# A change to a kernel

A Trainium2 kernel in raw Bass. Each change is traced through the code before it is run; then its result is given, and at the end why.

## The inputs

The reference program's inputs, by name, type and shape:

~~~text
dense_ctx: float32 [512, 16]
ids: int32 [512, 50]
tbl_0: float32 [1250, 300]
tbl_1: float32 [12500, 300]
tbl_2: float32 [1250, 300]
tbl_3: float32 [1250, 300]
tbl_4: float32 [1000, 300]
tbl_5: float32 [1000, 300]
tbl_6: float32 [1250, 300]
tbl_7: float32 [12500, 300]
tbl_8: float32 [12500, 300]
tbl_9: float32 [1250, 300]
tbl_10: float32 [1000, 300]
tbl_11: float32 [1250, 300]
tbl_12: float32 [12500, 300]
tbl_13: float32 [1000, 300]
tbl_14: float32 [1250, 300]
tbl_15: float32 [1250, 300]
tbl_16: float32 [1250, 300]
tbl_17: float32 [1250, 300]
tbl_18: float32 [1250, 300]
tbl_19: float32 [12500, 300]
tbl_20: float32 [1000, 300]
tbl_21: float32 [1000, 300]
tbl_22: float32 [1250, 300]
tbl_23: float32 [1250, 300]
tbl_24: float32 [1000, 300]
tbl_25: float32 [1000, 300]
tbl_26: float32 [1250, 300]
tbl_27: float32 [12500, 300]
tbl_28: float32 [1250, 300]
tbl_29: float32 [1000, 300]
tbl_30: float32 [1000, 300]
tbl_31: float32 [1000, 300]
tbl_32: float32 [1000, 300]
tbl_33: float32 [1000, 300]
tbl_34: float32 [1250, 300]
tbl_35: float32 [1000, 300]
tbl_36: float32 [1000, 300]
tbl_37: float32 [1250, 300]
tbl_38: float32 [1000, 300]
tbl_39: float32 [1250, 300]
tbl_40: float32 [1000, 300]
tbl_41: float32 [1000, 300]
tbl_42: float32 [1000, 300]
tbl_43: float32 [1250, 300]
tbl_44: float32 [1250, 300]
tbl_45: float32 [1250, 300]
tbl_46: float32 [1000, 300]
tbl_47: float32 [1000, 300]
tbl_48: float32 [1000, 300]
tbl_49: float32 [1000, 300]
r_label_embedding: float32 [512, 200, 300]
W_top1: float32 [216, 512]
b_top1: float32 [512]
W_top2: float32 [512, 256]
b_top2: float32 [256]
W_top3: float32 [256, 1]
L0_rec_w1: float32 [300, 8]
L0_rec_b1: float32 [8]
L0_rec_w2: float32 [8, 1]
L0_rec_w3: float32 [300, 8]
L0_rec_b3: float32 [8]
L0_rec_w4: float32 [8, 1]
L0_rec_w5: float32 [600, 300]
L0_rec_b5: float32 [300]
L0_rec_w6: float32 [300, 300]
L0_rec_b6: float32 [300]
L0_rec_w7: float32 [44850, 300]
L0_rec_b7: float32 [300]
L0_rec_w8: float32 [600, 300]
L0_rec_b8: float32 [300]
L0_rec_v: float32 [300, 4]
~~~

## The kernel

This version passes the check below.

~~~python
from contextlib import ExitStack
import numpy as np
import concourse.bass as bass
from concourse import mybir
F32 = mybir.dt.float32
I32 = mybir.dt.int32
ALU = mybir.AluOpType
ACT = mybir.ActivationFunctionType
AX = mybir.AxisListType
P = 128
B, F, E, K = 512, 50, 300, 200
T = 8
C = 4
BT = B // P
EC, ECH = 3, E // 3
CTX, H1, H2 = 16, 512, 256
KZ = K // 2
PAD = float(np.float32(-2 ** 32 + 1))
PAIRS = E * (E - 1) // 2
DG, TP = 5, 125
MIX = 2 * TP
MR = (E - MIX) // 2
TR = 2 + 2 * DG
ROUNDS = E // 2 // DG
HD = E + E // 2
REP = HD - MIX + 1
ROWS = HD + REP * DG
assert MR * DG == TP and ROUNDS * DG * 2 == E
HALVES = 2 * ROUNDS
JOIN, ALONE = 34, 38
VISITS = ([(u, 0, 1) for u in range(JOIN)] + [(u, 0, 2) for u in range(JOIN, HALVES)] + [(u, 1, 3) for u in range(JOIN)]
          + [(u, 2, 3) for u in range(JOIN, ALONE)] + [(u, 2, 4) for u in range(ALONE, HALVES)]
          + [(u, 3, 4) for u in range(ALONE)])
TH = TR // 2
RAWS = 4
CR = 8
WIDE = 3 * P
def visit_tiles(u):
    return TH - (u == HALVES - 1)
TILES = [(v, k) for v, (u, _, _) in enumerate(VISITS) for k in range(visit_tiles(u))]
ENDS = np.cumsum([visit_tiles(u) for u, _, _ in VISITS]).tolist()
BEGUN = np.concatenate([[0], np.cumsum([VISITS[v][2] - VISITS[v][1] for v, _ in TILES])])
FIRST_VISIT = [min(v for v, (_, lo, hi) in enumerate(VISITS) if lo <= t < hi) for t in range(BT)]
DONE = [max(x for x, (v, _) in enumerate(TILES) if VISITS[v][1] <= t < VISITS[v][2]) for t in range(BT)]
def later(x, n):
    return int(np.searchsorted(BEGUN, BEGUN[min(x, len(TILES))] + n))
GB = 64
FP = F // 2
GN = 5
NB = FP // GN
GROUPS = B // GB
SLOTS = 60
BATCHES = SLOTS // GN
EW = E + 2
STS = 2
LK = 10
LC = K // LK
CHUNKS = BT * LC
SBUFS, TBUFS = 8, 11
MORE = 56
BIG = (1, 7, 8, 12, 19, 27)
ORDER = BIG + tuple(f for f in range(F) if f not in BIG)
def block(k):
    if DG <= k < DG + 2:
        return k - DG, None
    return (2, k) if k < DG else (3, (k - 1 - DG) % DG)
FIRST_PART = [0] * DG + [1, 2] + [3] * (DG - 1) + [4]
def pair_order():
    p = np.arange(TP)
    blocks = [block(k) for k in range(TR)]
    row = np.stack([MIX + MR * n + p // DG if n < 2 else TP * (n - 2) + p for n, _ in blocks])
    shift = np.stack([p % DG if n < 2 else 0 * p + a for n, a in blocks])
    step = DG * (1 + np.arange(ROUNDS))[:, None, None]
    i, j, n = (row + shift) + 0 * step, row + step, row + 0 * step
    there = (step - shift < E // 2) | (n < TP) | (n >= E - (E // 2 - TP))
    return i % E, j % E, there
def label_slot(c):
    if c < MORE:
        return c % SBUFS, c // SBUFS + 1
    n, turn = (c - MORE) % TBUFS, (c - MORE) // TBUFS + 1
    return n, turn + (MORE // SBUFS if n < SBUFS else 0)
def chunk_before(c):
    mine = label_slot(c)[0]
    earlier = [n for n in range(c) if label_slot(n)[0] == mine]
    return earlier[-1] if earlier else None
def pool_rows(c):
    return 3 if c < MORE or c % 2 else 4
AHEAD = 2
VECTOR, TENSOR = {}, {}
def place_attention():
    def vector(x, *step):
        VECTOR.setdefault(x, []).append(step)
    def tensor(x, *step):
        TENSOR.setdefault(x, []).append(step)
    def weighed(x, j, b):
        vector(x, "weights", j, b)
        tensor(later(x, 4), "sum", j, b)
    def divided(x, j):
        vector(x, "rden", j, 0)
        tensor(later(x, 8), "transpose", j, 0)
        if j % 2:
            tensor(later(x, 16), "h", j // 2, 0)
    x = 0
    for j in range(AHEAD, GROUPS):
        for b in range(NB):
            size = 9 if j < 2 * AHEAD else 11 if x < TH * JOIN - 8 else 6
            for n in range(GN):
                vector(x + n * size // GN, "score", j, b * GN + n)
            x += size
            if j == AHEAD:
                continue
            if b == 0:
                vector(x - 1, "max", j - 1, 0)
            if b == 1:
                weighed(x - 1, j - 1, 0)
            if b in (2, 3):
                weighed(x - 2, j - 1, 2 * b - 3)
                weighed(x - 1, j - 1, 2 * b - 2)
            if b == 4:
                divided(x - 1, j - 1)
    j = GROUPS - 1
    vector(later(x, 4), "max", j, 0)
    for b in range(NB):
        weighed(later(x, 10 + 6 * b), j, b)
    divided(later(x, 50), j)
place_attention()
H_AT = {t: min(x for x, steps in TENSOR.items() if ("h", t, 0) in steps) for t in range(1, BT)}
LABELS_AT = {}
def place_labels():
    x = 0
    for c in range(CHUNKS):
        t = c // LC
        x = later(x, 14 if c < 2 * LC else 22) if c % LC else max(later(DONE[t], 18), later(x, 14))
        if t == BT - 1 or later(x, 8) >= len(TILES):
            return
        LABELS_AT[x] = c
place_labels()
LABEL_X = {c: x for x, c in LABELS_AT.items()}
CHAIN, TOWER = {}, {}
for t in range(BT - 1):
    CHAIN[later(DONE[t], 4)] = (t, 0)
    CHAIN[later(DONE[t], 9)] = (t, 1)
for t in range(BT):
    for half, steps in enumerate(((0, 1), (2, 3, 4, 5))):
        c = LC * t + LC // 2 * (half + 1) - 1
        if c in LABEL_X:
            for n, step in enumerate(steps):
                x = later(LABEL_X[c], 24 + 12 * n)
                if t == 0:
                    x = max(x, later(DONE[1], 60 + 24 * half + 12 * n))
                if x < len(TILES):
                    TOWER[x] = (t, step)
def build(nc, a, out):
    with ExitStack() as ctx:
        def sb(name, shape, dt=F32):
            return ctx.enter_context(nc.sbuf_tensor(name, shape, dt))
        def pb(name, shape):
            return ctx.enter_context(nc.psum_tensor(name, shape, F32))
        def sem(name):
            return ctx.enter_context(nc.semaphore(name))
        def chunks(ap):
            return ap.rearrange("p (c b) -> p c b", b=P)
        stream = sb("stream", [P, SLOTS, EW])
        sflat = stream[:, :, :].rearrange("p n e -> p (n e)")
        raw = sb("raw", [P, RAWS, TH * E])
        rflat = raw[:, :, :].rearrange("p s n -> p (s n)")
        first = sb("first", [P, BT, TR, P])
        flat0, flat1 = (first[:, 2 * n:2 * n + 2, :, :].rearrange("p t k n -> p (t k n)") for n in range(2))
        second = sb("second", [P, RAWS, 2, WIDE])
        cross = sb("cross", [P, CR, WIDE])
        early = sb("early", [P, 2 * EC * E + STS * GN * P])
        w5 = early[0:ECH, 0:2 * EC * E].rearrange("p (c e) -> p c e", c=2 * EC)
        st = early[:, 2 * EC * E:].rearrange("p (r m s b) -> p r m s b", r=STS, m=GN, s=2)
        spare = sb("spare", [P, LK * E])
        w12 = flat0[0:T, 0:2 * P].rearrange("p (a n) -> p a n", a=2)
        wsw = flat0[0:T, 2 * P:2 * P + 2 * (E + 1)].rearrange("p (a n) -> p a n", a=2)
        at = 2 * P + 2 * (E + 1)
        w6T = flat0[0:ECH, at:at + EC * E].rearrange("p (c e) -> p c e", c=EC)
        b6 = flat0[0:ECH, at + EC * E:at + EC * E + EC]
        vi, vj = (flat1[:, n * ROUNDS * TR * C:(n + 1) * ROUNDS * TR * C].rearrange("p (n c) -> p n c", c=C)
                  for n in range(2))
        wt1 = flat0[0:KZ, 0:2 * H1].rearrange("p (c n) -> p c n", c=2)
        wt2 = flat0[:, 2 * H1:2 * H1 + 4 * H2].rearrange("p (c n) -> p c n", c=4)
        at = 2 * H1 + 4 * H2
        wt1c, ctxT = flat0[0:CTX, at:at + H1], flat0[0:CTX, at + H1:at + H1 + B]
        w8 = sb("w8", [ECH, 2 * EC, E])
        hT = sb("hT", [ECH, EC, B])
        g = sb("g", [P, ROUNDS * TR])
        ident = sb("ident", [P, P])
        mask = sb("mask", [P, GB])
        b5 = sb("b5", [ECH, EC])
        brow = sb("brow", [1, 2, E])
        ones = sb("ones", [1, P])
        ids = sb("ids", [P, GROUPS * FP], I32)
        idx = sb("idx", [P, GROUPS * FP], I32)
        side = sb("side", [P, 1])
        wsc = sb("wsc", [P, 2, E + 1])
        junk = sb("junk", [P, 2, E])
        y_sb = junk[0:1, :, :].rearrange("p n e -> p (n e)")[:, 0:B]
        sa = sb("sa", [P, 2, 2, FP])
        es = sb("es", [P, 2, 2, FP])
        pr = sb("pr", [P, 2, 2, FP])
        absum = sb("absum", [P, 2, FP])
        padded = sb("padded", [P, FP], I32)
        padrow = sb("padrow", [P, FP])
        nm = sb("nm", [P, 2])
        swap = sb("swap", [P, 2])
        nmax = sb("nmax", [P, 2])
        rden = sb("rden", [P, 2])
        q_sb = sb("q_sb", [P, E])
        qT = sb("qT", [ECH, EC, 2, P])
        f7s = sb("f7s", [P, E])
        f7T = sb("f7T", [ECH, EC, P])
        o8 = sb("o8", [P, 2, E])
        z = sb("z", [P, 2, K])
        zT = qT[0:KZ, 0, :, :]
        h1T = chunks(wsc[:, :, :].rearrange("p a n -> p (a n)")[:, 0:4 * P])
        h2T = chunks(q_sb[:, 0:2 * P])
        wt3 = sb("wt3", [P, 2])
        bt1 = sb("bt1", [P, 4])
        bt2 = sb("bt2", [P, 2])
        acc = pb("acc", [P, BT, 512])
        xp = pb("xp", [P, 4, 512])
        o8p = xp[:, 3, 0:E]
        ajunk = o8p
        s_ids = sem("ids_loaded")
        s_pre = sem("score_weights_loaded")
        s_v = sem("v_loaded")
        s_wa = sem("early_weights_loaded")
        s_top = sem("top_weights_loaded")
        s_gat = [sem(f"gathered_{n}") for n in range(BATCHES)]
        s_raw = [sem(f"w7_loaded_{n}") for n in range(RAWS)]
        s_hp = [sem(f"h_plain_written_{n}") for n in range(BT)]
        s_hc = [sem(f"h_copies_written_{n}") for n in range(BT)]
        s_fi = [[sem(f"first_factors_loaded_{n}_{m}") for m in range(5)] for n in range(BT)]
        s_se = [sem(f"second_factors_loaded_{n}") for n in range(RAWS)]
        s_lab = [sem(f"labels_loaded_{n}") for n in range(TBUFS)]
        s_out = sem("out_written")
        s_ident = sem("ident_ready")
        s_side = sem("side_ready")
        s_idx = sem("table_rows_ready")
        s_mask = sem("mask_ready")
        s_wsp = sem("score_weights_summed")
        s_wsc = sem("score_weights_ready")
        s_gp = sem("g_product_ready")
        s_g = sem("g_ready")
        s_sco = sem("scores_ready")
        s_abs = sem("abs_sums_ready")
        s_e1 = sem("score_exp_ready")
        s_ms = sem("mask_steps")
        s_mx = sem("max_ready")
        s_pr = sem("softmax_exp_ready")
        s_st = sem("sum_weights_ready")
        s_ws = sem("batches_summed")
        s_rd = sem("rden_ready")
        s_q = sem("q_ready")
        s_qx = sem("q_transposed")
        s_qT = sem("qT_ready")
        s_hx = sem("h_product")
        s_h = sem("hT_ready")
        s_fo = sem("folded_weights_summed")
        s_fe = sem("folded_weights_ready")
        s_cr = sem("cross_ready")
        s_cf = sem("cross_multiplied")
        s_f7 = sem("f7_summed")
        s_f7s = sem("f7_taken")
        s_f7x = sem("f7_transposed")
        s_f7T = sem("f7T_ready")
        s_o8 = sem("o8_summed")
        s_o8t = sem("o8_taken")
        s_lu = sem("vector_labels_used")
        s_lp = sem("label_products")
        s_la = sem("label_products_summed")
        s_zx = sem("z_transposed")
        s_zT = sem("zT_ready")
        s_m1 = sem("h1_summed")
        s_h1 = sem("h1_ready")
        s_m2 = sem("h2_summed")
        s_h2 = sem("h2_ready")
        s_m3 = sem("y_summed")
        s_y = sem("y_ready")
        h_rows = nc.dram_tensor("h_rows", (ROWS, B), F32, kind="Internal").ap()
        engines = ctx.enter_context(nc.Block())
        def labels(c):
            n = label_slot(c)[0]
            size = LK * E
            if n < 6:
                return sflat[:, n * size:(n + 1) * size]
            if n == 6:
                return early[:, 0:size]
            if n == 7:
                return spare[:, :]
            if n < 10:
                return rflat[:, (n - 8) * size:(n - 7) * size]
            return flat1[:, 0:size]
        def batch(j, b):
            q = NB * j + b
            return q, q % BATCHES, 16 * GN * (q // BATCHES + 1)
        def slot(j, n):
            return (FP * j + n) % SLOTS
        HWRITES = 3
        TOPS = 7
        @engines.sync
        def _(sp):
            sp.dma_start(ids[:, :], a["ids"]).then_inc(s_ids, 16)
            sp.dma_start(w12, a["w24"]).then_inc(s_pre, 16)
            sp.dma_start(wsw, a["w13"]).then_inc(s_pre, 16)
            sp.dma_start(vi, a["vi"]).then_inc(s_v, 16)
            sp.dma_start(vj, a["vj"]).then_inc(s_v, 16)
            sp.dma_start(w5, a["w5"].rearrange("(c p) e -> p c e", p=ECH)).then_inc(s_wa, 16)
            sp.dma_start(w6T, a["w6T"].rearrange("(c p) e -> p c e", p=ECH)).then_inc(s_wa, 16)
            sp.dma_start(b6, a["b6"]).then_inc(s_wa, 16)
            sp.dma_start(b5[:, :], a["b5"]).then_inc(s_wa, 16)
            sp.dma_start(w8[:, :, :], a["w8"].rearrange("(c p) e -> p c e", p=ECH)).then_inc(s_wa, 16)
            for n, name in enumerate(("b7", "b8")):
                sp.dma_start(brow[0:1, n, :], a[name].rearrange("(o e) -> o e", o=1)).then_inc(s_wa, 16)
            def w7_load(v):
                if v >= RAWS:
                    sp.wait_ge(s_cf, ENDS[v - RAWS])
                r, s = divmod(VISITS[v][0], 2)
                sp.dma_start(raw[:, v % RAWS, :], a["w7"][r, s]).then_inc(s_raw[v % RAWS], 16)
            def second_load(v):
                u, lo, hi = VISITS[v]
                r, s = divmod(u, 2)
                if v >= RAWS:
                    sp.wait_ge(s_cr, ENDS[v - RAWS])
                for t in range(lo, hi):
                    if v == FIRST_VISIT[t]:
                        sp.wait_ge(s_hp[t], 16 * HWRITES)
                        sp.wait_ge(s_hc[t], 16 * HWRITES)
                row, again = DG * (r + 1) + TP * s, HD + DG * DG * (r + 1) + TP * s
                src = bass.AP(h_rows.tensor, row * B + lo * P, [[B, P], [(again - row) * B, 2], [1, (hi - lo) * P]])
                sp.dma_start(second[:, v % RAWS, :, 0:(hi - lo) * P], src).then_inc(s_se[v % RAWS], 16)
            for v in range(RAWS):
                w7_load(v)
            def h_out(t):
                bs = slice(t * P, (t + 1) * P)
                sp.wait_ge(s_h, t + 1)
                sp.dma_start(h_rows[0:E, bs].rearrange("(c p) b -> p c b", p=ECH), hT[:, :, bs]).then_inc(s_hp[t], 16)
                sp.dma_start(h_rows[E:E + ECH, bs], hT[:, 0, bs]).then_inc(s_hp[t], 16)
                sp.dma_start(h_rows[E + ECH:HD, bs], hT[0:HD - E - ECH, 1, bs]).then_inc(s_hp[t], 16)
            def first_plain(t, m, k, row, count):
                src = bass.AP(h_rows.tensor, row * B + t * P, [[B, P], [B, count], [1, P]])
                sp.dma_start(first[:, t, k:k + count, :], src).then_inc(s_fi[t][m], 16)
            def first_mixed(t, m, k):
                src = bass.AP(h_rows.tensor, (MIX + MR * (k - DG)) * B + t * P, [[B, MR], [B, DG], [1, P]])
                sp.dma_start(first[0:TP, t, k, :], src).then_inc(s_fi[t][m], 16)
            def first_loads(t):
                first_mixed(t, 1, DG)
                first_mixed(t, 2, DG + 1)
                first_plain(t, 3, DG + 2, TP + 1, DG - 1)
                first_plain(t, 4, TR - 1, TP, 1)
            def label_load(c):
                n = label_slot(c)[0]
                before = chunk_before(c)
                if before is not None:
                    sp.wait_ge(s_lu, before + 1)
                    sp.wait_ge(s_la, before + 1)
                sp.dma_start(labels(c), a["lab"][c]).then_inc(s_lab[n], 16)
            h_out(0)
            sp.wait_ge(s_wsc, 2)
            sp.wait_ge(s_fe, EC + 1)
            sp.wait_ge(s_g, 1)
            sp.wait_ge(s_hp[0], 16 * HWRITES)
            first_plain(0, 0, 0, 0, DG)
            second_load(0)
            first_loads(0)
            for v in range(1, RAWS):
                second_load(v)
            sent = 0
            for v in range(RAWS, len(VISITS)):
                second_load(v)
                w7_load(v)
                now, earlier = ENDS[v - RAWS], ENDS[v - RAWS - 1] if v > RAWS else 0
                for t in range(1, BT):
                    if earlier < later(H_AT[t], 8) <= now:
                        h_out(t)
                    if earlier < later(H_AT[t], 12) <= now:
                        sp.wait_ge(s_hp[t], 16 * HWRITES)
                        sp.wait_ge(s_hc[t], 16 * HWRITES)
                        first_plain(t, 0, 0, 0, DG)
                        first_loads(t)
                if earlier < later(H_AT[BT - 1], 16) <= now:
                    sp.wait_ge(s_ws, NB * GROUPS)
                    sp.wait_ge(s_hx, BT)
                if now >= later(H_AT[BT - 1], 16) and sent < SBUFS:
                    label_load(sent)
                    sent += 1
                if earlier < later(DONE[1], 1) <= now:
                    sp.wait_ge(s_cr, DONE[1] + 1)
                    sp.dma_start(wt1, a["wt1"][0:K, :].rearrange("(c p) n -> p c n", p=KZ)).then_inc(s_top, 16)
                    sp.dma_start(wt1c, a["wt1"][K:K + CTX, :]).then_inc(s_top, 16)
                    sp.dma_start(ctxT, a["ctxT"]).then_inc(s_top, 16)
                    sp.dma_start(wt2, a["wt2"].rearrange("(c p) n -> p c n", p=P)).then_inc(s_top, 16)
                    sp.dma_start(wt3[:, :], a["wt3"]).then_inc(s_top, 16)
                    sp.dma_start(bt1[:, :], a["bt1"]).then_inc(s_top, 16)
                    sp.dma_start(bt2[:, :], a["bt2"]).then_inc(s_top, 16)
                while sent >= SBUFS and sent - SBUFS in LABEL_X and sent < MORE + SBUFS \
                        and later(LABEL_X[sent - SBUFS], 8) <= now:
                    label_load(sent)
                    sent += 1
            for c in range(sent, CHUNKS):
                if label_slot(c) == (SBUFS, 1):
                    sp.wait_ge(s_cf, len(TILES))
                if label_slot(c) == (TBUFS - 1, 1):
                    sp.wait_ge(s_cr, len(TILES))
                label_load(c)
            sp.wait_ge(s_y, BT)
            sp.dma_start(out.rearrange("b o -> o b"), y_sb).then_inc(s_out, 16)
            sp.wait_ge(s_out, 16)
        @engines.gpsimd
        def _(pool):
            pool.memset(ident[:, :], 0.0).then_inc(s_ident, 1)
            pool.memset(ones[:, :], 1.0).then_inc(s_ident, 1)
            pool.wait_ge(s_ident, 2)
            pool.affine_select(out=ident[:, :], in_=ident[:, :], compare_op=ALU.not_equal, fill=1.0, base=0,
                               pattern=[[-1, P]], channel_multiplier=1).then_inc(s_ident, 1)
            pool.wait_ge(s_idx, 1)
            for j in range(GROUPS):
                for n in range(FP):
                    q, s, _ = batch(j, n // GN)
                    if n % GN == 0 and q >= BATCHES:
                        pool.wait_ge(s_ws, q - BATCHES + 1)
                    pool.indirect_dma_start(stream[:, slot(j, n), 0:E], None, a[f"pair_{n}"],
                                            bass.IndirectOffsetOnAxis(idx[:, j * FP + n:j * FP + n + 1], 0))\
                        .then_inc(s_gat[s], 16)
            for c in range(CHUNKS):
                t = c // LC
                if c % LC == 0:
                    pool.wait_ge(s_o8t, 2 * t + 1)
                n, turn = label_slot(c)
                pool.wait_ge(s_lab[n], 16 * turn)
                for k in range(LK - pool_rows(c), LK):
                    sl = labels(c)[:, k * E:(k + 1) * E]
                    ins = pool.tensor_tensor(sl, sl, o8[:, t % 2, :], ALU.mult)
                ins.then_inc(s_lp, 1)
        @engines.vector
        def _(dve):
            dve.memset(side[0:P // 2, :], 0.0).then_inc(s_side, 1)
            dve.memset(side[P // 2:P, :], 1.0).then_inc(s_side, 1)
            dve.wait_ge(s_ids, 16)
            dve.wait_ge(s_side, 2)
            dve.tensor_scalar(idx[:, :], ids[:, :], 2.0, side[:, 0:1], ALU.mult, ALU.add).then_inc(s_idx, 1)
            dve.memset(padrow[:, :], PAD)
            dve.memset(stream[:, :, E:E + 1], 1.0)
            dve.wait_ge(s_wsp, 1)
            for n in range(2):
                dve.tensor_copy(wsc[:, n, :], acc[:, n, 0:E + 1]).then_inc(s_wsc, 1)
            dve.wait_ge(s_ident, 3)
            dve.tensor_tensor(mask[:, :], ident[:, 0:GB], ident[:, GB:P], ALU.add).then_inc(s_mask, 1)
            dve.wait_ge(s_v, 32)
            dve.tensor_tensor(vi, vi, vj, ALU.mult).then_inc(s_gp, 1)
            dve.wait_ge(s_gp, 1)
            dve.tensor_reduce(g[:, :], vi, AX.X, ALU.add).then_inc(s_g, 1)
            dve.wait_ge(s_wsc, 2)
            def score(j, n):
                _, s, count = batch(j, n // GN)
                if n % GN == 0:
                    dve.wait_ge(s_gat[s], count)
                for a2 in range(2):
                    m = 2 * (FP * j + n) + a2
                    if m >= 2:
                        dve.wait_ge(s_sco, m - 1)
                    dve.scalar_tensor_tensor(junk[:, a2, :], stream[:, slot(j, n), 0:E], 1.0, wsc[:, a2, 0:E],
                                             ALU.mult, ALU.mult, accum_out=sa[:, j % 2, a2, n:n + 1]).then_inc(s_sco, 1)
            def maximum(j):
                dve.wait_ge(s_abs, FP * (j + 1))
                dve.tensor_scalar(padded[:, :], absum[:, j % 2, :], 0.0, None, ALU.is_equal).then_inc(s_ms, 1)
                dve.wait_ge(s_ms, 6 * j + 1)
                dve.wait_ge(s_e1, j + 1)
                for s in range(2):
                    dve.copy_predicated(es[:, j % 2, s, :], padded[:, :], padrow[:, :]).then_inc(s_ms, 1)
                dve.wait_ge(s_ms, 6 * j + 3)
                dve.tensor_reduce(nm[:, :], es[:, j % 2, :, :], AX.X, ALU.max).then_inc(s_ms, 1)
                dve.wait_ge(s_ms, 6 * j + 4)
                dve.tensor_scalar(swap[0:GB, :], nm[GB:P, :], -1.0, None, ALU.mult).then_inc(s_ms, 1)
                dve.tensor_scalar(swap[GB:P, :], nm[0:GB, :], -1.0, None, ALU.mult).then_inc(s_ms, 1)
                dve.wait_ge(s_ms, 6 * j + 6)
                if j:
                    dve.wait_ge(s_pr, j)
                dve.scalar_tensor_tensor(nmax[:, :], nm[:, :], -1.0, swap[:, :], ALU.mult, ALU.min).then_inc(s_mx, 1)
            def weights(j, b):
                q = NB * j + b
                if b == 0:
                    dve.wait_ge(s_pr, j + 1)
                if q >= STS:
                    dve.wait_ge(s_ws, q - STS + 1)
                shape = [P, GN, 2, GB]
                right = pr[:, j % 2, :, b * GN:(b + 1) * GN].rearrange("p s m -> p m s").unsqueeze(3).broadcast_to(shape)
                left = mask[:, :].unsqueeze(1).unsqueeze(1).broadcast_to(shape)
                dve.tensor_tensor(st[:, q % STS, :, :, :], left, right, ALU.mult).then_inc(s_st, 1)
            def denominator(j):
                dve.wait_ge(s_ws, NB * (j + 1))
                dve.reciprocal(rden[:, j % 2:j % 2 + 1], xp[:, j % 2, E:E + 1]).then_inc(s_rd, 1)
            taken = set()
            def cross_tile(x):
                v, n = TILES[x]
                u, lo, hi = VISITS[v]
                r, s = divmod(u, 2)
                k = TH * s + n
                for t in range(lo, hi):
                    if (t, FIRST_PART[k]) not in taken:
                        taken.add((t, FIRST_PART[k]))
                        dve.wait_ge(s_fi[t][FIRST_PART[k]], 16)
                if n == 0:
                    dve.wait_ge(s_se[v % RAWS], 16 * (v // RAWS + 1))
                if x >= CR:
                    dve.wait_ge(s_cf, x - CR + 1)
                again = int(k in (DG, DG + 1))
                dve.scalar_tensor_tensor(chunks(cross[0:TP, x % CR, 0:(hi - lo) * P]), first[0:TP, lo:hi, k, :],
                                         g[0:TP, TR * r + k:TR * r + k + 1],
                                         chunks(second[0:TP, v % RAWS, again, 0:(hi - lo) * P]), ALU.mult, ALU.mult)\
                    .then_inc(s_cr, 1)
            for j in range(AHEAD):
                for b in range(NB):
                    for n in range(GN):
                        score(j, GN * b + n)
                    if j and b == 0:
                        maximum(j - 1)
                    if j and b == 1:
                        weights(j - 1, 0)
                    if j and b in (2, 3):
                        weights(j - 1, 2 * b - 3)
                        weights(j - 1, 2 * b - 2)
                    if j and b == 4:
                        denominator(j - 1)
            maximum(AHEAD - 1)
            for b in range(NB):
                weights(AHEAD - 1, b)
            denominator(AHEAD - 1)
            def take_o8(t):
                dve.wait_ge(s_o8, t + 1)
                if t >= 2:
                    dve.wait_ge(s_lp, LC * (t - 1))
                if t:
                    dve.wait_ge(s_lu, LC * t)
                dve.tensor_copy(o8[:, t % 2, :], acc[:, t, 0:E]).then_inc(s_o8t, 1)
                dve.tensor_copy(o8p, acc[:, t, 0:E]).then_inc(s_o8t, 1)
                if t >= 2:
                    dve.wait_ge(s_zx, 2 * (t - 1))
                dve.wait_ge(s_o8t, 2 * t + 2)
            def label_chunk(c):
                t = c // LC
                if c % LC == 0:
                    take_o8(t)
                n, turn = label_slot(c)
                dve.wait_ge(s_lab[n], 16 * turn)
                for k in range(LK - pool_rows(c)):
                    sl = labels(c)[:, k * E:(k + 1) * E]
                    at = c % LC * LK + k
                    ins = dve.tensor_tensor_reduce(sl, sl, o8p, 1.0, 0.0, ALU.mult, ALU.add, z[:, t % 2, at:at + 1])
                ins.then_inc(s_lu, 1)
            done = 0
            for x in range(len(TILES)):
                cross_tile(x)
                for step, j, b in VECTOR.get(x, ()):
                    if step == "score":
                        score(j, b)
                    elif step == "max":
                        maximum(j)
                    elif step == "weights":
                        weights(j, b)
                    else:
                        denominator(j)
                if x in LABELS_AT:
                    label_chunk(LABELS_AT[x])
                    done += 1
            for c in range(done, CHUNKS):
                label_chunk(c)
        @engines.scalar
        def _(act):
            def abs_sums(j, b):
                _, s, count = batch(j, b)
                act.wait_ge(s_gat[s], count)
                for n in range(GN * b, GN * (b + 1)):
                    m = FP * j + n
                    if m:
                        act.wait_ge(s_abs, m)
                    act.activation(ajunk, stream[:, slot(j, n), 0:E], ACT.Abs, accum_out=absum[:, j % 2, n:n + 1])\
                        .then_inc(s_abs, 1)
            def exponentials(j):
                act.wait_ge(s_sco, 2 * FP * (j + 1))
                for s in range(2):
                    ins = act.activation(es[:, j % 2, s, :], sa[:, j % 2, s, :], ACT.Exp, bias=wsc[:, s, E:E + 1])
                ins.then_inc(s_e1, 1)
            def softmax(j):
                act.wait_ge(s_mx, j + 1)
                if j >= 2:
                    act.wait_ge(s_st, NB * (j - 1))
                for s in range(2):
                    ins = act.activation(pr[:, j % 2, s, :], es[:, j % 2, s, :], ACT.Exp, bias=nmax[:, s:s + 1])
                ins.then_inc(s_pr, 1)
            def take_q(j):
                act.wait_ge(s_rd, j + 1)
                if j:
                    act.wait_ge(s_qx, j)
                act.activation(q_sb[:, :], xp[:, j % 2, 0:E], ACT.Copy, scale=rden[:, j % 2:j % 2 + 1]).then_inc(s_q, 1)
            def take_qT(j):
                act.wait_ge(s_qx, j + 1)
                if j % 2 == 0 and j:
                    act.wait_ge(s_hx, j // 2)
                to = qT[:, :, :, j % 2 * GB:(j % 2 + 1) * GB].rearrange("p c s b -> p (c s) b")
                act.activation(to, xp[0:ECH, 2, 0:EC * P].rearrange("p (n b) -> p n b", b=GB), ACT.Copy).then_inc(s_qT, 1)
            again = h_rows[HD:ROWS, :].rearrange("(r a) b -> r a b", a=DG)
            def copies(ap):
                return ap.unsqueeze(1).broadcast_to([ap.shape[0], DG, ap.shape[1]])
            def take_h(t):
                act.wait_ge(s_hx, t + 1)
                for m in range(EC):
                    ins = act.activation(hT[:, m, t * P:(t + 1) * P], xp[0:ECH, 2, m * P:(m + 1) * P], ACT.Identity,
                                         bias=b5[:, m:m + 1])
                ins.then_inc(s_h, 1)
                act.wait_ge(s_h, t + 1)
                bs, at = slice(t * P, (t + 1) * P), E - MIX
                act.dma_start(again[0:at, :, bs], copies(hT[ECH - at:ECH, 2, bs])).then_inc(s_hc[t], 16)
                act.dma_start(again[at:at + ECH, :, bs], copies(hT[:, 0, bs])).then_inc(s_hc[t], 16)
                act.dma_start(again[at + ECH:REP, :, bs], copies(hT[0:REP - at - ECH, 1, bs])).then_inc(s_hc[t], 16)
            def folded():
                act.wait_ge(s_fo, 1)
                for m in range(EC):
                    act.activation(w8[:, m, :], xp[0:ECH, m, 0:E], ACT.Copy).then_inc(s_fe, 1)
                act.activation(brow[:, 1, :], acc[0:1, 3, 0:E], ACT.Copy).then_inc(s_fe, 1)
            for j0, j1 in ((0, AHEAD), (AHEAD, GROUPS)):
                for j in range(j0, j1):
                    later_one = j > j0
                    for b in range(NB):
                        abs_sums(j, b)
                        if b == 0 and later_one:
                            softmax(j - 1)
                            if j % 2 and j - 2 >= j0:
                                take_h(j // 2 - 1)
                    if j == 0:
                        folded()
                    exponentials(j)
                    if later_one:
                        take_q(j - 1)
                        if j == j1 - 1:
                            softmax(j)
                        take_qT(j - 1)
                take_q(j1 - 1)
                take_qT(j1 - 1)
                take_h(j1 // 2 - 1)
            def chain(t):
                if t < BT - 1:
                    act.wait_ge(s_f7, t + 1)
                else:
                    act.wait_ge(s_cf, len(TILES))
                if t:
                    act.wait_ge(s_f7x, t)
                act.activation(f7s[:, :], acc[:, t, 0:E], ACT.Copy).then_inc(s_f7s, 1)
                act.wait_ge(s_f7x, t + 1)
                if t:
                    act.wait_ge(s_o8, t)
                act.activation(f7T[:, :, :], chunks(xp[0:ECH, 2, 0:EC * P]), ACT.Copy).then_inc(s_f7T, 1)
            def label_sums(c):
                t = c // LC
                if t >= 2 and c % LC == 0:
                    act.wait_ge(s_zx, 2 * (t - 1))
                act.wait_ge(s_lp, c + 1)
                for k in range(LK - pool_rows(c), LK):
                    sl = labels(c)[:, k * E:(k + 1) * E]
                    at = c % LC * LK + k
                    ins = act.activation(sl, sl, ACT.Copy, accum_out=z[:, t % 2, at:at + 1])
                ins.then_inc(s_la, 1)
            def take_z(t, c):
                act.wait_ge(s_zx, 2 * t + c + 1)
                if t:
                    act.wait_ge(s_m1, t)
                act.activation(zT[:, c, :], xp[0:KZ, 0, c * P:(c + 1) * P], ACT.Copy).then_inc(s_zT, 1)
            def take_h1(t):
                act.wait_ge(s_m1, t + 1)
                if t:
                    act.wait_ge(s_m2, t)
                for m in range(4):
                    ins = act.activation(h1T[:, m, :], xp[:, 1, m * P:(m + 1) * P], ACT.Relu, bias=bt1[:, m:m + 1])
                ins.then_inc(s_h1, 1)
            def take_h2(t):
                act.wait_ge(s_m2, t + 1)
                if t:
                    act.wait_ge(s_m3, t)
                for m in range(2):
                    ins = act.activation(h2T[:, m, :], xp[:, 2, m * P:(m + 1) * P], ACT.Relu, bias=bt2[:, m:m + 1])
                ins.then_inc(s_h2, 1)
            def take_y(t):
                act.wait_ge(s_m3, t + 1)
                act.activation(y_sb[:, t * P:(t + 1) * P], xp[0:1, 0, 2 * P:3 * P], ACT.Copy).then_inc(s_y, 1)
            def tower(t, step):
                if step == 0:
                    take_z(t, 0)
                if step == 2:
                    take_z(t, 1)
                if step == 3:
                    take_h1(t)
                if step == 4:
                    take_h2(t)
                if step == 5:
                    take_y(t)
            for x in range(len(TILES)):
                if x in CHAIN and CHAIN[x][1] == 0:
                    chain(CHAIN[x][0])
                if x in LABELS_AT:
                    label_sums(LABELS_AT[x])
                if x in TOWER:
                    if TOWER[x] == (0, 3):
                        act.wait_ge(s_top, 16 * TOPS)
                    tower(*TOWER[x])
            done = len(LABEL_X)
            chain(BT - 1)
            for c in range(done, CHUNKS):
                label_sums(c)
                t = c // LC
                if c % LC == LC // 2 + 1 and (t, 0) not in TOWER.values():
                    tower(t, 0)
                if c % LC == 1 and t:
                    for step in range(2, 6):
                        if (t - 1, step) not in TOWER.values():
                            tower(t - 1, step)
            for step in range(2, 6):
                tower(BT - 1, step)
        @engines.tensor
        def _(pe):
            pe.wait_ge(s_pre, 32)
            for n in range(2):
                ins = pe.matmul(acc[:, n, 0:E + 1], w12[:, n, :], wsw[:, n, :], start=True, stop=True)
            ins.then_inc(s_wsp, 1)
            pe.wait_ge(s_ident, 3)
            pe.wait_ge(s_wa, 16 * 7)
            for m in range(EC):
                for c in range(EC):
                    pe.matmul(xp[0:ECH, m, 0:E], w6T[:, c, m * ECH:(m + 1) * ECH], w8[:, c, :],
                              start=c == 0, stop=c == EC - 1)
            pe.matmul(acc[0:1, 3, 0:E], ones[:, 0:1], brow[:, 1, :], start=True, stop=False)
            for c in range(EC):
                ins = pe.matmul(acc[0:1, 3, 0:E], b6[:, c:c + 1], w8[:, c, :], start=False, stop=c == EC - 1)
            ins.then_inc(s_fo, 1)
            pe.wait_ge(s_wsc, 2)
            pe.wait_ge(s_fe, EC + 1)
            for t in range(BT):
                pe.matmul(acc[:, t, 0:E], ones[:, :], brow[:, 0, :], start=True, stop=False, skip_group_check=True)
            def sum_batch(j, b):
                q = NB * j + b
                pe.wait_ge(s_st, q + 1)
                if b == 0 and j >= 2:
                    pe.wait_ge(s_q, j - 1)
                for n in range(GN):
                    ins = pe.matmul(xp[:, j % 2, 0:E + 1], st[:, q % STS, n, :, :].rearrange("p s b -> p (s b)"),
                                    stream[:, slot(j, GN * b + n), 0:E + 1], start=b == n == 0,
                                    stop=b == NB - 1 and n == GN - 1, skip_group_check=True)
                ins.then_inc(s_ws, 1)
            def transpose_q(j):
                pe.wait_ge(s_q, j + 1)
                if j % 2 == 0 and j:
                    pe.wait_ge(s_h, j // 2)
                if j % 2:
                    pe.wait_ge(s_qT, j)
                for c in range(EC):
                    ins = pe.transpose(xp[0:ECH, 2, c * P:(c + 1) * P], q_sb[:, c * ECH:(c + 1) * ECH], ident[:, :])
                ins.then_inc(s_qx, 1)
            def h_products(t):
                pe.wait_ge(s_qT, 2 * t + 2)
                for m in range(EC):
                    for n in range(2 * EC):
                        ins = pe.matmul(xp[0:ECH, 2, m * P:(m + 1) * P], w5[:, n, m * ECH:(m + 1) * ECH],
                                        qT[:, n % EC, n // EC, :], start=n == 0, stop=n == 2 * EC - 1)
                ins.then_inc(s_hx, 1)
            for j in range(AHEAD):
                if j:
                    transpose_q(j - 1)
                for b in range(NB):
                    sum_batch(j, b)
            transpose_q(AHEAD - 1)
            h_products(0)
            def multiply(x):
                v, n = TILES[x]
                u, lo, hi = VISITS[v]
                if n == 0:
                    pe.wait_ge(s_raw[v % RAWS], 16 * (v // RAWS + 1))
                pe.wait_ge(s_cr, x + 1)
                for t in range(lo, hi):
                    ins = pe.matmul(acc[:, t, 0:E], cross[0:TP, x % CR, (t - lo) * P:(t - lo + 1) * P],
                                    raw[0:TP, v % RAWS, n * E:(n + 1) * E], start=False, stop=x == DONE[t],
                                    skip_group_check=True)
                    if x == DONE[t] and t < hi - 1:
                        ins.then_inc(s_f7, 1)
                ins.then_inc(s_cf, 1)
            def chain_transposes(t):
                pe.wait_ge(s_f7s, t + 1)
                for c in range(EC):
                    ins = pe.transpose(xp[0:ECH, 2, c * P:(c + 1) * P], f7s[:, c * ECH:(c + 1) * ECH], ident[:, :])
                ins.then_inc(s_f7x, 1)
            def chain_products(t):
                pe.matmul(acc[:, t, 0:E], ones[:, :], brow[:, 1, :], start=True, stop=False, skip_group_check=True)
                for c in range(EC):
                    pe.matmul(acc[:, t, 0:E], hT[:, c, t * P:(t + 1) * P], w8[:, c, :], start=False, stop=False,
                              skip_group_check=True)
                pe.wait_ge(s_f7T, t + 1)
                for c in range(EC):
                    ins = pe.matmul(acc[:, t, 0:E], f7T[:, c, :], w8[:, EC + c, :], start=False, stop=c == EC - 1,
                                    skip_group_check=True)
                ins.then_inc(s_o8, 1)
            def tower(t, step):
                if step in (0, 2):
                    c = step // 2
                    pe.wait_ge(s_lu, LC * t + (c + 1) * LC // 2)
                    pe.wait_ge(s_la, LC * t + (c + 1) * LC // 2)
                    if t and c == 0:
                        pe.wait_ge(s_zT, 2 * t)
                    pe.transpose(xp[0:KZ, 0, c * P:(c + 1) * P], z[:, t % 2, c * KZ:(c + 1) * KZ], ident[:, :])\
                        .then_inc(s_zx, 1)
                if step == 0:
                    if t == 0:
                        pe.wait_ge(s_top, 16 * TOPS)
                    else:
                        pe.wait_ge(s_h1, t)
                    for m in range(4):
                        ms = slice(m * P, (m + 1) * P)
                        pe.matmul(xp[:, 1, ms], wt1c[:, ms], ctxT[:, t * P:(t + 1) * P], start=m == 0, stop=False,
                                  skip_group_check=True)
                if step in (1, 3):
                    c = step // 2
                    pe.wait_ge(s_zT, 2 * t + c + 1)
                    for m in range(4):
                        ms = slice(m * P, (m + 1) * P)
                        ins = pe.matmul(xp[:, 1, ms], wt1[:, c, ms], zT[:, c, :], start=False, stop=c == 1,
                                        skip_group_check=True)
                    if c == 1:
                        ins.then_inc(s_m1, 1)
                if step == 4:
                    pe.wait_ge(s_h1, t + 1)
                    if t:
                        pe.wait_ge(s_h2, t)
                    for m in range(2):
                        for c in range(4):
                            ins = pe.matmul(xp[:, 2, m * P:(m + 1) * P], wt2[:, c, m * P:(m + 1) * P], h1T[:, c, :],
                                            start=c == 0, stop=c == 3)
                    ins.then_inc(s_m2, 1)
                if step == 5:
                    pe.wait_ge(s_h2, t + 1)
                    if t:
                        pe.wait_ge(s_y, t)
                    for c in range(2):
                        ins = pe.matmul(xp[0:1, 0, 2 * P:3 * P], wt3[:, c:c + 1], h2T[:, c, :], start=c == 0, stop=c == 1)
                    ins.then_inc(s_m3, 1)
            for x in range(len(TILES)):
                multiply(x)
                for step, j, b in TENSOR.get(x, ()):
                    if step == "sum":
                        sum_batch(j, b)
                    elif step == "transpose":
                        transpose_q(j)
                    else:
                        h_products(j)
                if x in CHAIN:
                    t, part = CHAIN[x]
                    if part == 0:
                        chain_transposes(t)
                    else:
                        chain_products(t)
                if x in TOWER:
                    tower(*TOWER[x])
            chain_transposes(BT - 1)
            chain_products(BT - 1)
            for t in range(BT):
                for step in range(6):
                    if (t, step) not in TOWER.values():
                        tower(t, step)
def layout(inputs):
    f = {k: np.ascontiguousarray(v) for k, v in inputs.items()}
    i, j, there = pair_order()
    lo, hi = np.minimum(i, j), np.maximum(i, j)
    grid = np.full((ROUNDS, TR, P), PAIRS)
    grid[:, :, 0:TP] = np.where(there, lo * (2 * E - 1 - lo) // 2 + hi - lo - 1, PAIRS)
    w7 = np.concatenate([f["L0_rec_w7"], np.zeros((1, E), np.float32)])
    d = {}
    for n in range(FP):
        pair = [f[f"tbl_{m}"] for m in ORDER[2 * n:2 * n + 2]]
        both = np.zeros((max(len(x) for x in pair), 2, E), np.float32)
        for m in range(2):
            both[:len(pair[m]), m] = pair[m]
        d[f"pair_{n}"] = both.reshape(-1, E)
    halves = grid.reshape(ROUNDS, 2, TH, P).transpose(0, 1, 3, 2)
    d["w7"] = w7[halves].reshape(ROUNDS, 2, P, TH * E)
    v = np.concatenate([f["L0_rec_v"], np.zeros((1, C), np.float32)])
    for name, n in (("vi", i), ("vj", j)):
        at = np.full((ROUNDS, TR, P), E)
        at[:, :, 0:TP] = np.where(there, n, E)
        d[name] = np.ascontiguousarray(v[at.reshape(ROUNDS * TR, P).T])
    ids = f["ids"][:, list(ORDER)].reshape(GROUPS, GB, FP, 2)
    d["ids"] = ids.transpose(3, 1, 0, 2).reshape(P, GROUPS * FP)
    d["w13"] = np.stack([np.concatenate([f[f"L0_rec_w{n}"].T, f[f"L0_rec_b{n}"][:, None]], 1) for n in (1, 3)], 1)
    d["w24"] = np.stack([np.repeat(f[f"L0_rec_w{n}"], P, 1) for n in (2, 4)], 1)
    d["w5"], d["w6T"], d["w8"] = f["L0_rec_w5"], f["L0_rec_w6"].T, f["L0_rec_w8"]
    for n in (5, 6):
        d[f"b{n}"] = f[f"L0_rec_b{n}"].reshape(EC, ECH).T
    for n in (7, 8):
        d[f"b{n}"] = f[f"L0_rec_b{n}"]
    d["lab"] = f["r_label_embedding"].reshape(BT, P, LC, LK * E).transpose(0, 2, 1, 3).reshape(BT * LC, P, LK * E)
    d["wt1"], d["wt2"] = f["W_top1"], f["W_top2"]
    d["wt3"] = np.ascontiguousarray(f["W_top3"].reshape(2, P).T)
    d["bt1"] = np.ascontiguousarray(f["b_top1"].reshape(4, P).T)
    d["bt2"] = np.ascontiguousarray(f["b_top2"].reshape(2, P).T)
    d["ctxT"] = np.ascontiguousarray(f["dense_ctx"].T)
    return {k: np.ascontiguousarray(x) for k, x in d.items()}
def kernel(**inputs):
    import concourse.bacc as bacc
    from concourse.bass_utils import run_bass_kernel_spmd
    nc = bacc.Bacc("TRN2", target_bir_lowering=False, num_devices=1)
    arrays = layout({k: np.asarray(v) for k, v in inputs.items()})
    aps = {k: nc.dram_tensor(f"in_{k}", v.shape, mybir.dt.from_np(v.dtype), kind="ExternalInput").ap()
           for k, v in arrays.items()}
    out = nc.dram_tensor("out_y", (B, 1), F32, kind="ExternalOutput").ap()
    build(nc, aps, out)
    r = run_bass_kernel_spmd(nc, [{f"in_{k}": v for k, v in arrays.items()}], core_ids=[0])
    return r.results[0]["out_y"]
~~~

## The check

Each version is built for the chip and then run in the instruction-level simulator with its race detector on. The run must end, and the outputs must be finite and agree with the reference within bounds. A version can fail by a data race, a semaphore race, a deadlock, NaN or inf, wrong values, a read of memory that it has not written, or a refusal by the build. The simulator fills memory that was never written with NaN and refuses most reads of bytes that still belong to an earlier tile. The race detector takes semaphore waits and drains, with what follows from them, as order. Queue order serves between TensorE's matmuls and transposes, except in the row-tile case below; on another engine it does not order a compute instruction's write after an earlier compute instruction's read, whatever the distance. It also counts as data races, when nothing orders them, two engines on one PSUM bank and 32-partition quadrant, reads included; two matmuls from different row tiles of one tiling mode into one bank and quadrant; and two Pool instructions in which different Q7 cores both read or both write the same 16 partitions, the cores being counted from each operand's start partition. A wait on an engine's compute instruction covers its earlier compute instructions. Most reads of SBUF or PSUM bytes last written under another tensor's name are refused, padding included.

## Change 1, to the kernel above

~~~diff
--- before.py
+++ after.py
@@ -84,7 +84,7 @@
     earlier = [n for n in range(c) if label_slot(n)[0] == mine]
     return earlier[-1] if earlier else None
 def pool_rows(c):
-    return 3 if c < MORE or c % 2 else 4
+    return 0 if c in LABEL_X else 3 + (1 - c % 2)
 AHEAD = 2
 VECTOR, TENSOR = {}, {}
 def place_attention():
@@ -430,6 +430,9 @@
                     pool.wait_ge(s_o8t, 2 * t + 1)
                 n, turn = label_slot(c)
                 pool.wait_ge(s_lab[n], 16 * turn)
+                if c in LABEL_X:
+                    pool.nop().then_inc(s_lp, 1)
+                    continue
                 for k in range(LK - pool_rows(c), LK):
                     sl = labels(c)[:, k * E:(k + 1) * E]
                     ins = pool.tensor_tensor(sl, sl, o8[:, t % 2, :], ALU.mult)
@@ -657,6 +660,9 @@
                 if t >= 2 and c % LC == 0:
                     act.wait_ge(s_zx, 2 * (t - 1))
                 act.wait_ge(s_lp, c + 1)
+                if c in LABEL_X:
+                    act.nop().then_inc(s_la, 1)
+                    return
                 for k in range(LK - pool_rows(c), LK):
                     sl = labels(c)[:, k * E:(k + 1) * E]
                     at = c % LC * LK + k
~~~

### Trace

1. Hunks.
   - `pool_rows` becomes 0 for `c in LABEL_X`, otherwise 4 for even c and 3 for odd c. It moves rows of `labels(c)` and columns of `z` among Pool, ACT and DVE.
   - Pool: for c in `LABEL_X`, a nop increments `s_lp` after the waits on `s_o8t` and `s_lab`.
   - ACT: for c in `LABEL_X`, a nop increments `s_la` after the `s_lp` wait.

2. Which chunks are in `LABEL_X`? `place_labels` counts c upward, so the set is a prefix. Half-visits have 6 tiles (5 at u = 59). After DONE[1] come 4 single visits (24 units), then 22 double ones (about 262 units), so DONE[2] lies near +286. Another 228 units end the tiles near +514. Chunk 20 starts no earlier than +18 and spacing is 22, so chunk 29 is near +216, chunk 39 near +436, chunk 40 near +450 and chunk 42 near +494. The prefix is about 0..42. `pool_rows` is first called inside `build`, where the later global exists.

3. Are all ten z columns written? DVE runs `range(LK - pool_rows(c))`, which is 10 rows for c = 0, 29 and 42, writing columns `c % LC * LK + k`. For c = 44, DVE does 0..5, and Pool and ACT do 6..9. For c = 79, DVE does 0..6 and the others 7..9. Each column is written once, in rows loaded by `label_load`. With a nonempty range outside the set, `ins` is defined in both loops.

4. Counts: each chunk still adds one to `s_lu`, `s_lp` and `s_la`, so 80 each. `take_o8(2)` waits `s_lp` 20 and `take_o8(3)` waits 40, both reached by nops. Pool reads no `o8` for those chunks, so an early nop exposes nothing there. The first real Pool chunk, about 43, follows the `s_o8t` 5 wait made at c=40.

5. Could `s_lab` race? Chunk 8 reloads slot 0 after `s_lu` 1 and `s_la` 1. The Pool wait on `s_lab[0]` precedes its nop, ACT's wait on `s_lp` precedes its own nop, and DVE's wait precedes `s_lu`. All waits are therefore ordered before the next increment. The chain is the same for chunk 42, and its reload of the bytes follows DVE's last `tensor_tensor_reduce` through `s_lu`.

6. Could nop increments mix with engine increments on one semaphore? Nops are a prefix on both queues, and engine increments come only later. Thresholds cannot be met out of order.

7. Deadlock: ACT at `LABELS_AT[x]` waits for Pool's nop, which needs only the load and `o8`. That is less than before. The loads keep their order and no cycle appears.

8. z reuse: DVE at t=2 writes `z[:, 0]`, and `take_o8(2)` waits `s_zx` 2. PE transposes wait `s_lu` 10, 20, 30, 40, which now covers every z value of chunks 0..39. For t=2, the wait for 50 ends on real ACT and DVE work.

9. What did `s_la` cover besides z? The Trainium skill's PSUM page says a trailing nop's semaphore is not a completion signal for engine work. At t=0, ACT reads of banks 0 and 1 by `take_q` are covered by PE's `s_q` waits, and bank 2 by `s_f7s`.

10. At t=1, PE `tower(1, 0)` transposes into `xp[0:KZ, 0, 0:P]`. ACT's `take_y(0)` reads `xp[0:1, 0, 2 * P:3 * P]`, in the same bank and quadrant. PE waits `s_lu` 30, `s_la` 30 and `s_zT` 2 there; its `s_y` wait comes only in step 5. `take_y(0)` sits near DONE[1]+120 or later, before chunk 29 at +216. Formerly the real activation of chunk 29 carried the order; now a nop does. `s_zT` 2 precedes `take_y(0)`, and `chain(2)` comes only near +290. No second semaphore closes this pair.

11. Does the nop still carry it? The check states that a wait on an engine's compute instruction covers its earlier compute instructions. If ACT's nop counts as such an instruction, `s_la` 30 covers `take_y(0)`; if it is taken as sequencer-only, the pair is a bank conflict. In time the read ends many tiles before the transpose, so values stay right.

12. Elsewhere, `take_z(1, 0)` against step 2 is closed by `s_zT` 3 in step 1, `take_h1(0)` by `s_h1` 1, and `take_h2(0)` by the wait in step 5. For t=2, `s_la` 50 is a real activation. Operands of the extra DVE rows match those already used: SBUF label and PSUM `o8p`, one PSUM input.

13. Weighing: arithmetic, counts and buffer reuse hold. The riskiest access is the t=1 transpose into bank 0 after `take_y(0)`, closed only by `pe.wait_ge(s_la, ...)` on the nop of chunk 29. Under the check's stated coverage rule that order is expected to count, so a pass is somewhat likelier; otherwise the first failure would be a data race.

Verdict before the run: it passes the check (chance of passing: 62 in 100).

### Result

The version failed with a data race.

~~~text
PsumBankConflict: PSUM bank conflict (core 0): PE WRITE(xp) and the earlier Activation READ(xp) both use PSUM bank 4, partitions 0-31, and nothing orders them: the earlier instruction is Activation instruction #289 and engine PE is only synchronized with Activation instructions through #288.
Prior Instruction I-6435 : ACT Activation wait:S[y_summed]>=1 out=[dt.float32@junk_set:[[600, 1], [1, 128]]] in=[dt.float32@xp_set+256:[[2048, 1], [1, 128]], 0, 1, 0] func=ActivationFunctionType.Copy  update:S[y_ready]++1
Current Instruction I-8989 :  PE Matmult wait:S[zT_ready]>=2 out=[dt.float32@xp_set:[[2048, 100], [1, 128]]] in=[dt.float32@ident_set:[[128, 128], [1, 128]], dt.float32@z_set+200:[[400, 128], [1, 100]]] start_tensor_calc=True stop_tensor_calc=True is_transpose=True tile_size=(128, 128) tile_position=(0, 0)  update:S[z_transposed]++1
~~~

## Trying a fix

Step 10 found it: Activation #289, `take_y(0)` with `s_y` as `y_ready`, against PE's `tower(1, 0)` transpose in bank 4, which is `xp` bank 0. Coverage stops at #288, so the `s_la` nop does not carry the read. PE must wait on `s_y` itself.

~~~diff
--- before.py
+++ after.py
@@ -812,4 +812,5 @@
                     if t and c == 0:
                         pe.wait_ge(s_zT, 2 * t)
+                        pe.wait_ge(s_y, t)
                     pe.transpose(xp[0:KZ, 0, c * P:(c + 1) * P], z[:, t % 2, c * KZ:(c + 1) * KZ], ident[:, :])\
                         .then_inc(s_zx, 1)
~~~

`s_y` reaches t on the completion of `take_y(t - 1)`, so the transpose follows that read. PE issues step 5 of t - 1 before step 0 of t, and ACT takes y before z, so no cycle appears. The count rises only after the later step 5. Other bank reuses in the chain and the tower have `s_zT`, `s_h1`, `s_h2`, `s_f7s` or `s_f7T`. The remaining risk is another pair that a nop had covered. Chance of passing: 88 in 100.

The patched version passed the check.

The run bears out that the missing order was between `take_y(0)` and the transpose, and it reports no other pair that a nop had covered; the patched version was not run on a chip. The patch cures the fault and keeps the nops. PE needs the wait at t = 1 only: at t = 2 `s_f7s` 4 and at t = 3 `s_la` 70 already cover the copy. `pe.wait_ge(s_y, t)` in step 5 is now redundant.

## Why change 1 failed

The Trainium skill's PSUM page gives the rule: a nop runs on the sequencer, and its increment does not signal that earlier engine work is complete. Before the change `s_la` 30 came from chunk 29's last activation, queued after `take_y(0)`, and so covered the read. On a chip the order is missing too, and the PSUM page makes such a collision an error. Many tiles separate the two accesses, so whether they would ever meet is unclear.

The trace in hindsight. Step 10 found the exact pair and rightly said that no second semaphore closes it. Step 11 left open whether `act.nop().then_inc(s_la, 1)` carries `take_y(0)`, and step 13 leaned on the check's coverage rule, as if a nop counted as a compute instruction of the engine. Step 9 had already cited the page that denies it. Applying that to the nop of chunk 29 gives the data race before the run.

In step 10 the count of 30 holds (`LC * t + LC // 2` for t = 1), and `take_y(0)` at +120 is placed before chunk 29, but chunk 29 is near +144, not +216. Step 2 took the spacing of 22 for every chunk, while `place_labels` uses 14 for `c < 2 * LC`. Chunk 39 is then near +284, chunk 40 near +304 and chunk 49 near +502, so `LABEL_X` is 0..49 and not 0..42. Step 3's example of c = 44 is therefore one of the all-DVE chunks, and the first real Pool chunk in step 4 is 50.

The ending "values stay right" in step 11 rests on timing, which is no order. Step 12's closings for t = 1 use `s_zT`, `s_h1` and `s_h2`, which sit on real activations, and they stand. Its claim that `s_la` 50 is a real activation, made for ACT in step 8 too, is false: that increment is the nop of chunk 49. There `take_y(1)` is covered instead by `s_f7s` 4, which PE waits for in `chain_transposes(BT - 1)` before `tower(2, 0)`.

To carry over. When an engine instruction that increments a semaphore is replaced by a nop, list every earlier access of that engine which waiters relied on, such as a PSUM read in the same bank and quadrant, and find another completion increment for each. Do not count the nop as one, unless its engine has waited for or drained that access before it.
